# A change to a kernel

A Trainium2 kernel in raw Bass. Each change is traced through the code before it is run; then its result is given, and at the end why.

## The inputs

From the reference program:

~~~python
kernel_name = 'mk_adaln_attn_ffn_d1_seqx_r8_b8c92d'
~~~

The reference program's inputs, by name, type and shape:

~~~text
x: float32 [128, 32, 512]
cond_128: float32 [128, 128]
fside_S_0: float32 [32]
L0_cond_W0: float32 [128, 128]
L0_cond_b0: float32 [128]
L0_cond_W1: float32 [128, 128]
L0_cond_b1: float32 [128]
L0_cond_W2: float32 [128, 8]
L0_cond_b2: float32 [8]
L0_cond_weight: float32 [8, 32, 32, 1]
L0_cond_bias_k: float32 [8, 32]
L0_attn_in_proj_w: float32 [10304, 512]
L0_attn_conv_weight: float32 [6144, 4]
L0_attn_conv_bias: float32 [6144]
L0_attn_dt_bias: float32 [64]
L0_attn_A_log: float32 [64]
L0_attn_D: float32 [64]
L0_attn_norm_weight: float32 [4096]
L0_attn_out_proj_w: float32 [512, 4096]
L0_cond2_weight: float32 [32, 8, 9]
L0_cond2_c_weight: float32 [32, 128]
L0_ffn_qweight: int32 [8, 512, 16]
L0_ffn_lut4: float32 [512, 16]
L0_ffn_lut8: float32 [512, 256]
L0_ffn_bias: float32 [512]
~~~

## The kernel

This version passes the check below. Parts that the changes do not touch are left out, as marked.

~~~python
from contextlib import ExitStack
import concourse.bass as bass
from concourse import mybir
F32 = mybir.dt.float32
F32R = mybir.dt.float32r
I32 = mybir.dt.int32
U8 = mybir.dt.uint8
ALU = mybir.AluOpType
ACT = mybir.ActivationFunctionType
AX = mybir.AxisListType
ds = bass.ds
P = 128
NB, L, DM = 128, 32, 512
TOK = NB * L
BLK = 512
NBLK = TOK // BLK
TT = BLK // P
BT = P // L
KC = DM // P
H, HP, NS, G = 64, 64, 128, 8
INNER = H * HP
GN = G * NS
CONV = INNER + 2 * GN
HG = H // G
GI = INNER // G
CT = GI // P
TAPS = 4
EPS = 1e-5
NEXP = 8
NCODE = 256
OT = DM // P
NIT = G * NBLK
NW4, NW8 = 15, 17
NLOW = 16
KW = 9
R = 4
NQ = (KW - 1 + R - 1) // R + 1
XW = DM + R * (NQ - 1)
CG = 8
NSQ = P
NCBQ = KW * R
MASK_T2 = 64.0 * 64.0 * (1.0 + 2.0 ** -23)
DECAY_FLOOR = -200.0
LOGA_CAP = 85.0
PASSES = ((0, 0), (0, 1), (1, 0))
NCV = 2 + CT
NWC = NCV + CT + KC
SEGB = TT * HG * L // 512
NSTAGE = 4
PREP = 8
PROJ_BANK = (0, 1, 2, 0, 1, 2, 0, 1, 2, 0)
class Shared:
    pass
def stage1(nc, a, sh):
    with ExitStack() as ctx:
        def sb(name, shape, dt=F32):
            return ctx.enter_context(nc.sbuf_tensor(name, shape, dt))
        def sem(name):
            return ctx.enter_context(nc.semaphore(name))
        cond = sb("cond", [NB, 128])
        cond_t = sb("cond_t", [128, NB])
        cw = sb("cw", [L, 128])
        cw_t = sb("cw_t", [128, L])
        w0 = sb("w0", [128, 128])
        w1 = sb("w1", [128, 128])
        b0 = sb("b0", [128, 1])
        b1 = sb("b1", [128, 1])
        w2 = sb("w2", [128, NEXP])
        b2 = sb("b2", [NB, NEXP])
        experts = sb("experts", [NEXP, L * L])
        bias_k = sb("bias_k", [NEXP, L])
        side = sb("side", [NB, L])
        h1 = sb("h1", [128, NB])
        h2 = sb("h2", [128, NB])
        logit = sb("logit", [NB, NEXP])
        nmax = sb("nmax", [NB, 1])
        esum = sb("esum", [NB, 1])
        erec = sb("erec", [NB, 1])
        att = sb("att", [NB, NEXP])
        att_t = sb("att_t", [NEXP, NB])
        agg = sb("agg", [NB, L, L])
        aggb = sb("aggb", [NB, 2, L], F32R)
        ctxb = sb("ctxb", [NB, L])
        mix = sb("mix", [P, NBLK * TT, P])
        aggb_row = sb("aggb_row", [2, TOK], F32R)
        ones_row = sb("ones_row", [2, P], F32R)
        wdt = sb("wdt", [H, DM])
        wdt_t = sb("wdt_t", [P, 2, KC, H], F32R)
        dtb = sb("dtb", [H, 1])
        dt_t = sb("dt_t", [H, TOK])
        sp_e = sb("sp_e", [H, BLK])
        alog = sb("alog", [P, H])
        xb = [sb(f"xb{u}", [P, TT, DM]) for u in range(2)]
        ht = [sb(f"ht_out{u}", [P, 2, KC, BLK], F32R) for u in range(2)]
        qw = sb("qw", [P, OT, 8, 16], I32)
        high_bits = sb("high_bits", [P, 4, OT, DM], U8)
        hi_sum = sb("hi_sum", [P, OT, DM])
        lut4 = sb("lut4", [P, OT, NLOW])
        leaf = [sb(f"leaf4_{n}", [P, DM]) for n in range(3)]
        w4 = sb("w4", [P, OT, DM])
        p_mlp = ctx.enter_context(nc.psum_tensor("p_mlp", [P, 512], F32))
        p_agg = [ctx.enter_context(nc.psum_tensor(f"p_agg{u}", [P, 512], F32)) for u in range(2)]
        p_wdt = ctx.enter_context(nc.psum_tensor("p_wdt", [P, 512], F32))
        p_h = [ctx.enter_context(nc.psum_tensor(f"p_h{u}", [P, 512], F32)) for u in range(2)] + p_agg
        p_dt = [ctx.enter_context(nc.psum_tensor(f"p_dt{u}", [P, 512], F32)) for u in range(2)]
        s_ld = sem("s1_loaded")
        s_q = sem("s1_q_loaded")
        s_const = sem("s1_const")
        s_pe = sem("s1_pe")
        s_act = sem("s1_act")
        s_dve = sem("s1_dve")
# ... lines 112 to 120 left out
        s_dtpos = sem("s1_dtpos")
        s_dtexp = sem("s1_dtexp")
        s_dtsp = sem("s1_dtsp")
        s_dtT = sem("s1_dtT")
        s_dt = sem("s1_dt")
        s_neg = sem("s1_neg")
        s_bits = sem("s1_bits")
        s_lutx = sem("s1_lutx")
        s_w4 = sem("s1_w4")
        with nc.Block() as block:
            @block.sync
            def _(sp):
                small = [(cond[:, :], a["cond_128"]), (cw[:, :], a["L0_cond2_c_weight"]),
                         (w0[:, :], a["L0_cond_W0"]), (w1[:, :], a["L0_cond_W1"]),
                         (b0[:, :], a["L0_cond_b0"].rearrange("(p o) -> p o", o=1)),
                         (b1[:, :], a["L0_cond_b1"].rearrange("(p o) -> p o", o=1)),
                         (w2[:, :], a["L0_cond_W2"]),
                         (b2[:, :], a["L0_cond_b2"].partition_broadcast(NB)),
                         (experts[:, :], a["L0_cond_weight"].rearrange("k o i u -> k (o i u)")),
                         (bias_k[:, :], a["L0_cond_bias_k"]),
                         (side[:, :], a["fside_S_0"].partition_broadcast(NB)),
                         (wdt[:, :], a["L0_attn_in_proj_w"][INNER + CONV:INNER + CONV + H, :]),
                         (dtb[:, :], a["L0_attn_dt_bias"].rearrange("(p o) -> p o", o=1)),
                         (alog[:, :], a["L0_attn_A_log"].partition_broadcast(P))]
                for dst, src in small:
                    sp.dma_start(dst, src).then_inc(s_ld, 16)
                sh.n_small = 16 * len(small)
                x_blk = a["x"].rearrange("b i d -> (b i) d").rearrange("(j t p) d -> j p t d", t=TT, p=P)
                def load_x(j, u):
                    sp.dma_start(xb[u][:, :, :], x_blk[ds(j, 1)].rearrange("o p t d -> p (o t) d")).then_inc(s_x[u], 16)
                for u in range(2):
                    sp.sem_inc(s_hst[u], 16)
                    load_x(u, u)
                sp.wait_ge(s_dve, 11)
                sp.dma_start(sh.agg_d.rearrange("b i o -> b (i o)"), agg[:, :, :].rearrange("b i o -> b (i o)")).then_inc(s_rt, 16)
                sp.dma_start(sh.aggb_d.rearrange("h b o -> b h o"), aggb[:, :, :].bitcast(F32)).then_inc(s_rt, 16)
                sp.dma_start(sh.ctxb_d, ctxb[:, :]).then_inc(s_rt, 16)
                sp.wait_ge(s_rt, 48)
                sp.wait_ge(s_const, 4)
                agg_v = sh.agg_d.rearrange("(t c) i o -> c i t o", c=BT)
                for c in range(BT):
                    sp.dma_start(mix[c * L:(c + 1) * L, :, c * L:(c + 1) * L], agg_v[c]).then_inc(s_mix, 16)
                sp.dma_start(aggb_row[:, :].bitcast(F32), sh.aggb_d.rearrange("h b o -> h (b o)")).then_inc(s_mix, 16)
                with sp.Fori(0, NBLK // 2 - 1) as jj:
                    for u in range(2):
                        sp.wait_ge(s_hp, KC * (2 * jj + u + 1))
                        load_x(2 * jj + u + 2, u)
                        sp.wait_ge(s_lo, KC * (2 * jj + u + 1) + KC)
                        sp.dma_start(sh.h_d[ds(2 * jj + u, 1)].rearrange("o p n -> p (o n)"),
                                     ht[u][:, :, :, :].rearrange("p a k n -> p (a k n)").bitcast(F32)).then_inc(s_hst[u], 16)
                for u in range(2):
                    sp.wait_ge(s_lo, KC * (NBLK - 2 + u + 1) + KC)
                    sp.dma_start(sh.h_d[NBLK - 2 + u], ht[u][:, :, :, :].rearrange("p a k n -> p (a k n)").bitcast(F32)).then_inc(s_hst[u], 16)
                for u in range(2):
                    sp.wait_ge(s_hst[u], 16 * (NBLK // 2) + 16)
                sp.wait_ge(s_w4, NW4 * OT)
                sp.dma_start(sh.w4_d, w4[:, :, :].rearrange("p t i -> p (t i)")).then_inc(s_rt, 16)
                sp.wait_ge(s_rt, 64)
            @block.gpsimd
            def _(pool):
                q_v = a["L0_ffn_qweight"].rearrange("n (t p) w -> t p n w", p=P)
                for t in range(OT):
                    pool.dma_start(qw[:, t, :, :], q_v[t]).then_inc(s_q, 16)
                pool.dma_start(lut4[:, :, :], a["L0_ffn_lut4"].rearrange("(t p) c -> p t c", p=P)).then_inc(s_q, 16)
                pool.dma_start(sh.lut8[:, :, :], a["L0_ffn_lut8"].rearrange("(t p) c -> p t c", p=P)).then_inc(s_q, 16)
                pool.memset(sh.ident[:, :], 0.0).then_inc(s_const, 1)
                pool.memset(ones_row[:, :].bitcast(F32), 1.0).then_inc(s_const, 1)
                pool.wait_ge(s_const, 2)
                pool.affine_select(out=sh.ident[:, :], in_=sh.ident[:, :], compare_op=ALU.not_equal, fill=1.0,
                                   base=0, pattern=[[-1, P]], channel_multiplier=1).then_inc(s_const, 1)
                pool.memset(mix[:, :, :], 0.0).then_inc(s_const, 1)
                pool.iota(sh.code_no[:, :], pattern=[[1, NLOW]], base=0, channel_multiplier=0,
                          allow_small_or_imprecise_dtypes=True).then_inc(s_const, 1)
                pool.memset(sh.mask_cb[:, :], 1.0).then_inc(s_const, 1)
                pool.memset(sh.mask_gt[:, :], 1.0).then_inc(s_const, 1)
                pool.wait_ge(s_const, 7)
                n = 7
                for m, tri in ((sh.mask_cb, "le"), (sh.mask_gt, "gt")):
                    v = m[:, :].rearrange("p (c l) -> p c l", l=L)
                    sel = [(0, [[-L, BT], [0, L]], 1), (L - 1, [[L, BT], [0, L]], -1)]
                    sel.append((0, [[L, BT], [1, L]], -1) if tri == "le" else (-1, [[-L, BT], [-1, L]], 1))
                    for base, pat, cm in sel:
                        pool.affine_select(out=v, in_=v, compare_op=ALU.is_ge, fill=0.0, base=base, pattern=pat,
                                           channel_multiplier=cm).then_inc(s_const, 1)
                        n += 1
                        pool.wait_ge(s_const, n)
                pool.memset(sh.neg_half[:, :], -0.5).then_inc(s_const, 1)
                pool.memset(sh.ones[:, :], 1.0).then_inc(s_const, 1)
            @block.tensor
            def _(pe):
                pe.wait_ge(s_ld, sh.n_small)
                pe.wait_ge(s_const, 4)
                pe.transpose(p_mlp[:, 0:NB], cond[:, :], sh.ident[:, :])
                pe.transpose(p_mlp[:, NB:NB + L], cw[:, :], sh.ident[0:L, 0:L]).then_inc(s_pe, 1)
                for k in range(KC):
                    ins = pe.transpose(p_wdt[:, k * H:(k + 1) * H], wdt[:, k * P:(k + 1) * P], sh.ident[0:H, 0:H])
                ins.then_inc(s_pe, 1)
                pe.wait_ge(s_dve, 2)
                pe.matmul(p_mlp[:, 160:160 + L], cond_t[:, :], cw_t[:, :], start=True, stop=True).then_inc(s_pe, 1)
                pe.matmul(p_mlp[:, 256:256 + NB], w0[:, :], cond_t[:, :], start=True, stop=True).then_inc(s_pe, 1)
                pe.wait_ge(s_act, 2)
                pe.matmul(p_mlp[:, 384:384 + NB], w1[:, :], h1[:, :], start=True, stop=True).then_inc(s_pe, 1)
                pe.wait_ge(s_act, 3)
                pe.matmul(p_mlp[:, 192:192 + NEXP], h2[:, :], w2[:, :], start=True, stop=True).then_inc(s_pe, 1)
                pe.wait_ge(s_dve, 7)
                pe.transpose(p_agg[0][0:NEXP, 0:NB], att[:, :], sh.ident[:, :]).then_inc(s_pe, 1)
                pe.wait_ge(s_dve, 8)
                for u in range(2):
                    pe.matmul(p_agg[u][:, :], att_t[:, :], experts[:, u * 512:(u + 1) * 512], start=True, stop=True)
                pe.matmul(p_mlp[:, 208:208 + L], att_t[:, :], bias_k[:, :], start=True, stop=True).then_inc(s_pe, 1)
                pe.wait_ge(s_mix, 16 * (BT + 1))
                with pe.Fori(0, NBLK // 2) as jj:
                    def mix_chunk(u, k):
                        j = 2 * jj + u
                        pe.wait_ge(s_lo, KC * j + k + 1)
                        for t in range(TT):
                            pe.matmul(p_h[k][:, t * P:(t + 1) * P], xb[u][:, t, k * P:(k + 1) * P],
                                      mix[:, ds(TT * j + t, 1), :].rearrange("p o n -> p (o n)"),
                                      start=(t == 0), stop=False, skip_group_check=True)
                        pe.matmul(p_h[k][:, :], ones_row[:, :], aggb_row[:, ds(BLK * j, BLK)],
                                  start=False, stop=True, skip_group_check=True).then_inc(s_hp, 1)
                    def dt_block(u):
                        j = 2 * jj + u
                        pe.wait_ge(s_lo, KC * (j + 1) + KC)
                        pe.wait_ge(s_dtpos, j + 1)
                        for n, (l, r) in enumerate(PASSES):
                            for k in range(KC):
                                ins = pe.matmul(p_dt[u][0:H, :], wdt_t[:, l, k, :], ht[u][:, r, k, :],
                                                start=(n == 0 and k == 0), stop=(n == 2 and k == KC - 1))
                        ins.then_inc(s_dtp, 1)
                    pe.wait_ge(s_x[0], 16 * jj + 16)
                    for k in range(KC):
                        mix_chunk(0, k)
                    pe.wait_ge(s_x[1], 16 * jj + 16)
                    mix_chunk(1, 0)
                    mix_chunk(1, 1)
                    dt_block(0)
                    mix_chunk(1, 2)
                    mix_chunk(1, 3)
                    dt_block(1)
                pe.wait_ge(s_dtpos, NBLK + 2)
                for j in range(NBLK):
                    pe.wait_ge(s_dtsp, j + 2)
                    pe.wait_ge(s_dt, j + 1)
                    for t in range(TT):
                        ins = pe.transpose(p_dt[j % 2][:, t * H:(t + 1) * H], dt_t[:, j * BLK + t * P:j * BLK + (t + 1) * P], sh.ident[0:H, 0:H])
                    ins.then_inc(s_dtT, 1)
            @block.scalar
            def _(act):
                act.wait_ge(s_pe, 2)
                act.activation(wdt_t[:, 0, :, :].rearrange("p k h -> p (k h)"), p_wdt[:, 0:KC * H], ACT.Copy).then_inc(s_act, 1)
                act.wait_ge(s_pe, 4)
                act.activation(h1[:, :], p_mlp[:, 256:256 + NB], ACT.Gelu, bias=b0[:, :]).then_inc(s_act, 1)
                act.wait_ge(s_pe, 5)
                act.activation(h2[:, :], p_mlp[:, 384:384 + NB], ACT.Gelu, bias=b1[:, :]).then_inc(s_act, 1)
                act.wait_ge(s_dve, 5)
                act.activation(att[:, :], logit[:, :], ACT.Exp, bias=nmax[:, :], accum_out=esum[:, :]).then_inc(s_act, 1)
                act.wait_ge(s_const, 15)
                act.activation(sh.mask_gtr[:, :], sh.mask_gt[:, :], ACT.Copy).then_inc(s_neg, 1)
                act.wait_ge(s_neg, 2)
                act.activation(sh.neg_a[:, :], alog[:, :], ACT.Exp).then_inc(s_neg, 1)
                def softplus_log(j, u):
                    act.wait_ge(s_dtp, j + 1)
                    act.wait_ge(s_dtsp, j + 1)
                    act.activation(sp_e[:, :], p_dt[u][0:H, :], ACT.Abs, bias=dtb[:, :]).then_inc(s_dtabs, 1)
                    act.wait_ge(s_dtabs, j + 1)
                    act.activation(sp_e[:, :], sp_e[:, :], ACT.Exp, scale=-1.0).then_inc(s_dtexp, 1)
                    act.wait_ge(s_dtexp, 2 * j + 1)
                    act.activation(sp_e[:, :], sp_e[:, :], ACT.Ln, bias=1.0).then_inc(s_dtexp, 1)
                def high_pair(jj, first):
                    for u in range(2):
                        act.wait_ge(s_hst[u], 16 * jj + 16)
                        act.wait_ge(s_dtpos, 2 * jj + u + 1)
                        for k in range(KC):
                            act.wait_ge(s_hp, KC * (2 * jj + u) + k + 1)
                            act.activation(ht[u][:, 0, k, :], p_h[k][:, :], ACT.Copy).then_inc(s_hi, 1)
                        if not (first and u == 0):
                            softplus_log(2 * jj + u - 1, 1 - u)
                high_pair(0, True)
                with act.Fori(1, NBLK // 2) as jj:
                    high_pair(jj, False)
                softplus_log(NBLK - 1, 1)
            @block.vector
            def _(dve):
                qbyte = qw[:, :, :, :].rearrange("p t n w -> p (t n w)").bitcast(U8).rearrange(
                    "p (t n w k) -> p n t w k", t=OT, n=8, k=4)
                def take_bits(first, last):
                    for half, planes in enumerate((sh.low_bits, high_bits)):
                        for s in range(first, last):
                            ins = dve.tensor_scalar(planes[:, :, :, :].rearrange("p n t (w s) -> p n t w s", s=32)[:, :, :, :, s],
                                                    qbyte[:, 4 * half:4 * half + 4, :, :, s // 8], s % 8, 1,
                                                    ALU.logical_shift_right, ALU.bitwise_and)
                    ins.then_inc(s_bits, 1)
                dve.sem_inc(s_lo, KC)
                dve.sem_inc(s_dtpos, 2)
                dve.sem_inc(s_dtsp, 1)
                dve.sem_inc(s_dt, 2)
                dve.wait_ge(s_pe, 1)
                dve.tensor_copy(cond_t[:, :], p_mlp[:, 0:NB]).then_inc(s_dve, 1)
                dve.tensor_copy(cw_t[:, :], p_mlp[:, NB:NB + L]).then_inc(s_dve, 1)
                dve.wait_ge(s_act, 1)
                dve.tensor_tensor(wdt_t[:, 1, :, :].rearrange("p k h -> p (k h)"), p_wdt[:, 0:KC * H],
                                  wdt_t[:, 0, :, :].rearrange("p k h -> p (k h)").bitcast(F32), ALU.subtract).then_inc(s_dve, 1)
                dve.wait_ge(s_q, 16 * (OT + 2))
                take_bits(0, 14)
                dve.wait_ge(s_pe, 6)
                dve.tensor_tensor(logit[:, :], p_mlp[:, 192:192 + NEXP], b2[:, :], ALU.add).then_inc(s_dve, 1)
                dve.wait_ge(s_dve, 4)
                dve.tensor_reduce(nmax[:, :], logit[:, :], axis=AX.X, op=ALU.max, negate=True).then_inc(s_dve, 1)
                dve.wait_ge(s_act, 4)
                dve.reciprocal(erec[:, :], esum[:, :]).then_inc(s_dve, 1)
                dve.wait_ge(s_dve, 6)
                dve.tensor_scalar(att[:, :], att[:, :], erec[:, :], None, ALU.mult).then_inc(s_dve, 1)
                dve.wait_ge(s_pe, 7)
                dve.tensor_copy(att_t[:, :], p_agg[0][0:NEXP, 0:NB]).then_inc(s_dve, 1)
                take_bits(14, 32)
                dve.wait_ge(s_pe, 8)
                for u in range(2):
                    half = L // 2
                    dve.tensor_copy(agg[:, :, u * half:(u + 1) * half].rearrange("b i o -> b o i"),
                                    p_agg[u][:, :].rearrange("b (o i) -> b o i", i=L))
                dve.tensor_copy(aggb[:, 0, :], p_mlp[:, 208:208 + L]).then_inc(s_dve, 1)
                dve.tensor_tensor(ctxb[:, :], p_mlp[:, 160:160 + L], side[:, :], ALU.add).then_inc(s_dve, 1)
                dve.wait_ge(s_dve, 9)
                dve.tensor_tensor(aggb[:, 1, :], p_mlp[:, 208:208 + L], aggb[:, 0, :].bitcast(F32), ALU.subtract).then_inc(s_dve, 1)
                dve.wait_ge(s_ld, sh.n_small)
                dve.wait_ge(s_neg, 1)
                dve.tensor_scalar(alog[:, :], alog[:, :], LOGA_CAP, None, ALU.min).then_inc(s_neg, 1)
                for lut in (lut4, sh.lut8):
                    pair = lut[:, :, :].rearrange("p t (c u) -> p t c u", u=2).bitcast(I32)
                    dve.tensor_tensor(pair[:, :, :, 1], pair[:, :, :, 1], pair[:, :, :, 0], ALU.bitwise_xor).then_inc(s_lutx, 1)
                dve.wait_ge(s_bits, 2)
                dve.tensor_scalar(sh.mask0[:, :, :], sh.low_bits[:, 0, :, :], -1.0, None, ALU.mult).then_inc(s_bits, 1)
                dve.scalar_tensor_tensor(hi_sum[:, :, :], high_bits[:, 1, :, :], 2.0, high_bits[:, 0, :, :],
                                         ALU.mult, ALU.add).then_inc(s_bits, 1)
                for b in (2, 3):
                    dve.wait_ge(s_bits, 2 + b)
                    dve.scalar_tensor_tensor((hi_sum if b == 2 else sh.hi)[:, :, :], high_bits[:, b, :, :], float(1 << b), hi_sum[:, :, :],
                                             ALU.mult, ALU.add).then_inc(s_bits, 1)
                dve.wait_ge(s_const, 15)
                dve.tensor_reduce(sh.mask_le[:, :], sh.mask_cb[:, :].rearrange("p (c l) -> p l c", l=L), axis=AX.X,
                                  op=ALU.add).then_inc(s_bits, 1)
                dve.wait_ge(s_neg, 3)
                dve.tensor_scalar(sh.neg_a[:, :], sh.neg_a[:, :], -1.0, None, ALU.mult).then_inc(s_neg, 1)
                dve.wait_ge(s_bits, 7)
                dve.wait_ge(s_lutx, 2)
                def softplus(j, u):
                    blk = dt_t[:, ds(BLK * j, BLK)]
                    dve.wait_ge(s_dtabs, j + 1)
                    dve.tensor_scalar(blk, p_dt[u][0:H, :], dtb[:, :], 0.0, ALU.add, ALU.max).then_inc(s_dtpos, 1)
                    dve.wait_ge(s_dtexp, 2 * j + 2)
                    dve.wait_ge(s_dtpos, j + 3)
                    dve.tensor_tensor(blk, blk, sp_e[:, :], ALU.add).then_inc(s_dtsp, 1)
                def low_pair(jj):
                    def pair(n, dst, done=0):
                        if NW4 * jj + done:
                            dve.wait_ge(s_w4, NW4 * jj + done)
                        dve.tensor_scalar(dst.bitcast(I32), sh.mask0[:, jj, :], lut4[:, jj, 2 * n + 1:2 * n + 2].bitcast(I32),
                                          lut4[:, jj, 2 * n:2 * n + 1].bitcast(I32), ALU.bitwise_and, ALU.bitwise_xor).then_inc(s_w4, 1)
                    def join(b, dst, src, done):
                        dve.wait_ge(s_w4, NW4 * jj + done)
                        dve.copy_predicated(dst, sh.low_bits[:, b, jj, :], src).then_inc(s_w4, 1)
                    def low_part(u, k):
                        dve.wait_ge(s_hi, KC * (2 * jj + u) + k + 1)
                        dve.tensor_tensor(ht[u][:, 1, k, :], p_h[k][:, :], ht[u][:, 0, k, :].bitcast(F32), ALU.subtract).then_inc(s_lo, 1)
                    la, (lb, lc, ld) = w4[:, jj, :], [x[:, :] for x in leaf]
                    low_part(0, 0)
                    pair(0, la)
                    pair(1, lb)
                    low_part(0, 1)
                    pair(2, lc)
# ... lines 392 to 404 left out
                    low_part(1, 1)
                    pair(7, ld, 11)
                    low_part(1, 2)
                    join(1, lc, ld, 12)
                    low_part(1, 3)
                    join(2, lb, lc, 13)
                    softplus(2 * jj, 0)
                    join(3, la, lb, 14)
                for jj in range(NBLK // 2):
                    low_pair(jj)
                softplus(NBLK - 1, 1)
                for j in range(NBLK):
                    dve.wait_ge(s_dtT, j + 1)
                    dve.tensor_copy(sh.dt[:, TT * j:TT * (j + 1), :].rearrange("p t h -> p (t h)"), p_dt[j % 2][:, 0:TT * H]).then_inc(s_dt, 1)
                dve.wait_ge(s_neg, 4)
                dve.wait_ge(s_dt, NBLK + 2)
def stage2(nc, a, sh):
    with ExitStack() as ctx:
        def sb(name, shape, dt=F32):
            return ctx.enter_context(nc.sbuf_tensor(name, shape, dt))
        def sem(name):
            return ctx.enter_context(nc.semaphore(name))
# ... lines 427 to 453 left out
        bank = [ctx.enter_context(nc.psum_tensor(f"bank{n}", [P, 512], F32)) for n in range(8)]
        XT, SEG, CB, YB, OUT, SSQ, NEXT = (3, 4), (5, 7), 6, (6, 7), (2, 3, 4, 5), 6, (5, 1)
# ... lines 456 to 499 left out
        NCP, NDP = 6, 3
        NPJ = NCV + CT
        with nc.Block() as block:
# ... lines 503 to 506 left out
            def load_conv_params(g, queue):
                for lo, n, c0 in ((0, 1, INNER + g * NS), (1, 1, INNER + GN + g * NS), (2, CT, g * GI)):
                    queue.dma_start(cvw[:, lo:lo + n, :], cw[ds(c0, n * P), :].rearrange("(c p) k -> p c k", p=P)).then_inc(s_cvp, 16)
                    queue.dma_start(cvb[:, lo:lo + n], cb[ds(c0, n * P), :].rearrange("(c p) o -> p (c o)", p=P)).then_inc(s_cvp, 16)
            def load_d_norm(g, queue):
# ... lines 512 to 592 left out
            def _(pool):
                pool.sem_inc(s_segr, 2)
                with pool.Fori(0, NIT) as it:
                    for half in range(2):
                        pool.wait_ge(s_adt, 4 * it + 3 + half)
                        pool.wait_ge(s_seg, SEGB * it + SEGB)
                        pool.tensor_tensor(segr[:, half, :, :], adts[:, half, :].bitcast(F32).unsqueeze(2).to_broadcast([P, TT * HG, L]),
                                           sh.mask_le[:, :].unsqueeze(1).to_broadcast([P, TT * HG, L]), ALU.mult).then_inc(s_segr, 1)
                    pool.wait_ge(s_rv, it + 2)
                    pool.tensor_tensor(r[:, :], rv[:, :], sh.neg_half[:, 0:TT], ALU.pow).then_inc(s_r, 1)
# ... lines 603 to 787 left out
                            def pair(n, dst, done):
                                w8_step(done)
                                dve.tensor_scalar(dst.bitcast(I32), sh.mask0[:, wt_tile, :], lut8[:, ds(NLOW * it + 2 * n + 1, 1)],
                                                  lut8[:, ds(NLOW * it + 2 * n, 1)], ALU.bitwise_and, ALU.bitwise_xor).then_inc(s_w8, 1)
                            def join(b, dst, src, done=None):
                                if done is not None:
                                    w8_step(done)
                                    dve.sem_inc(s_w8go, 1)
                                dve.copy_predicated(dst, sh.low_bits[:, b, wt_tile, :], src).then_inc(s_w8, 1)
# ... lines 797 to 903 left out
def stage3(nc, a, sh, out):
    with ExitStack() as ctx:
        def sb(name, shape, dt=F32):
            return ctx.enter_context(nc.sbuf_tensor(name, shape, dt))
        def sem(name):
            return ctx.enter_context(nc.semaphore(name))
# ... lines 910 to 914 left out
        ctxb = sb("ctx_all", [P, TOK])
        bias = sb("bias", [P, DM])
# ... lines 917 to 926 left out
        p_cv = [ctx.enter_context(nc.psum_tensor(f"p_cv{u}", [P, 512], F32)) for u in range(2)]
        p_ss = [ctx.enter_context(nc.psum_tensor(f"p_ss{u}", [P, 512], F32)) for u in range(2)]
        p_y = [[ctx.enter_context(nc.psum_tensor(f"p_y{u}{q}", [P, 512], F32)) for q in range(2)] for u in range(2)]
# ... lines 930 to 1084 left out
            def _(act):
                w_v = a["L0_cond2_weight"].rearrange("(q o) i k -> q i o k", o=CG)
                for s in range(R // 2, R):
                    for q in range(L // CG):
                        lo = s * L + q * CG
                        act.dma_start(cbn[lo:lo + CG, :, :], w_v[q]).then_inc(s_cbn, 16)
                n = 0
                for q in (1, 0):
                    for r in range(R):
                        act.wait_ge(s_wps, n + 1)
                        act.activation(wq[:, q, 0, r, :], p_tr[n % 4][:, :], ACT.Copy).then_inc(s_whi, 1)
                        n += 1
                with act.Fori(0, NBLK) as j:
                    for t in range(TT):
                        act.wait_ge(s_x3, TT * j + t + 3)
                        act.wait_ge(s_y, TT * j + t + 1)
                        act.activation(x3t[:, 0, t, :, :], x3[t % 2][:, :, :], ACT.Copy).then_inc(s_x3hi, 1)
                        act.wait_ge(s_sqs, TT * j + t + 1)
                        act.activation(sq[t % 2][:, :, :], x3[t % 2][:, :, :], ACT.Square).then_inc(s_sq, 1)
# ... lines 1104 to 1175 left out
def build(nc, a, out):
    sh = Shared()
    with ExitStack() as ctx:
        def sb(name, shape, dt=F32):
            return ctx.enter_context(nc.sbuf_tensor(name, shape, dt))
        ctx.enter_context(nc.allow_non_contiguous_dma(reason="parameters laid out by channel, a few KB"))
        sh.ident = sb("ident", [P, P])
        sh.ones = sb("ones", [P, P])
        sh.w8 = sb("w8", [P, OT, DM])
        attn = ctx.enter_context(ExitStack())
        def sb2(name, shape, dt=F32):
            return attn.enter_context(nc.sbuf_tensor(name, shape, dt))
        sh.mask_cb = sb2("mask_cb", [P, P])
        sh.mask_gt = sb2("mask_gt", [P, P])
        sh.mask_gtr = sb2("mask_gtr", [P, P], F32R)
        sh.mask_le = sb2("mask_le", [P, L])
        sh.neg_half = sb2("neg_half", [P, TT])
        sh.code_no = sb2("code_no", [P, NLOW])
        sh.dt = sb2("dt_all", [P, TOK // P, H])
        sh.neg_a = sb2("neg_a", [P, H])
        sh.mask0 = sb2("mask0", [P, OT, DM], I32)
        sh.low_bits = sb2("low_bits", [P, 4, OT, DM], U8)
        sh.hi = sb2("hi_code", [P, OT, DM], U8)
        sh.lut8 = sb2("lut8", [P, OT, NCODE])
        sh.h_d = nc.dram_tensor("h_d", (NBLK, P, 2 * KC * BLK), F32).ap()
        sh.acc_d = nc.dram_tensor("acc_d", (TOK, DM), F32).ap()
        sh.agg_d = nc.dram_tensor("agg_d", (NB, L, L), F32).ap()
        sh.aggb_d = nc.dram_tensor("aggb_d", (2, NB, L), F32).ap()
        sh.ctxb_d = nc.dram_tensor("ctxb_d", (NB, L), F32).ap()
        sh.wt_d = nc.dram_tensor("wt_d", (G, NWC, P, 2 * KC * P), F32).ap()
        sh.w4_d = nc.dram_tensor("w4_d", (P, OT * DM), F32).ap()
# ... lines 1207 to 1210 left out
_INS = ["x", "cond_128", "fside_S_0", "L0_cond_W0", "L0_cond_b0", "L0_cond_W1", "L0_cond_b1", "L0_cond_W2", "L0_cond_b2",
# ... lines 1212 to 1214 left out
def kernel(**inputs):
# ... lines 1216 to 1220 left out
    for name in _INS:
        v = np.ascontiguousarray(inputs[name])
        arrays[f"in_{name}"] = v
        aps[name] = nc.dram_tensor(f"in_{name}", v.shape, mybir.dt.from_np(v.dtype), kind="ExternalInput").ap()
    out = nc.dram_tensor("out_0", (NB, L, DM), F32, kind="ExternalOutput").ap()
# ... lines 1226 to 1229 left out
~~~

## The check

Each version is built for the chip and then run in the instruction-level simulator with its race detector on. The run must end, and the outputs must be finite and agree with the reference within bounds. A version can fail by a data race, a semaphore race, a deadlock, NaN or inf, wrong values, a read of memory that it has not written, or a refusal by the build. The simulator fills memory that was never written with NaN and refuses most reads of bytes that still belong to an earlier tile.

## Change 1, to the kernel above

~~~diff
--- before.py
+++ after.py
@@ -48,6 +48,7 @@
 SEGB = TT * HG * L // 512
 NSTAGE = 4
 PREP = 8
+NLD, NLD2 = 10, 4
 PROJ_BANK = (0, 1, 2, 0, 1, 2, 0, 1, 2, 0)
 class Shared:
     pass
@@ -93,8 +94,8 @@
         xb = [sb(f"xb{u}", [P, TT, DM]) for u in range(2)]
         ht = [sb(f"ht_out{u}", [P, 2, KC, BLK], F32R) for u in range(2)]
         qw = sb("qw", [P, OT, 8, 16], I32)
-        high_bits = sb("high_bits", [P, 4, OT, DM], U8)
-        hi_sum = sb("hi_sum", [P, OT, DM])
+        bits = sb("bits", [P, 8, OT, DM], U8)
+        byte_ones = sb("byte_ones", [P, 4], U8)
         lut4 = sb("lut4", [P, OT, NLOW])
         leaf = [sb(f"leaf4_{n}", [P, DM]) for n in range(3)]
         w4 = sb("w4", [P, OT, DM])
@@ -103,7 +104,9 @@
         p_wdt = ctx.enter_context(nc.psum_tensor("p_wdt", [P, 512], F32))
         p_h = [ctx.enter_context(nc.psum_tensor(f"p_h{u}", [P, 512], F32)) for u in range(2)] + p_agg
         p_dt = [ctx.enter_context(nc.psum_tensor(f"p_dt{u}", [P, 512], F32)) for u in range(2)]
+        p_dtT = [p_mlp, p_wdt]
         s_ld = sem("s1_loaded")
+        s_ld2 = sem("s1_loaded_later")
         s_q = sem("s1_q_loaded")
         s_const = sem("s1_const")
         s_pe = sem("s1_pe")
@@ -127,31 +130,25 @@
         s_bits = sem("s1_bits")
         s_lutx = sem("s1_lutx")
         s_w4 = sem("s1_w4")
+        s_plane = sem("s1_plane")
+        def by_position(plane):
+            return plane.rearrange("p t (w s k) -> p t w k s", s=8, k=4)
         with nc.Block() as block:
             @block.sync
             def _(sp):
-                small = [(cond[:, :], a["cond_128"]), (cw[:, :], a["L0_cond2_c_weight"]),
-                         (w0[:, :], a["L0_cond_W0"]), (w1[:, :], a["L0_cond_W1"]),
-                         (b0[:, :], a["L0_cond_b0"].rearrange("(p o) -> p o", o=1)),
-                         (b1[:, :], a["L0_cond_b1"].rearrange("(p o) -> p o", o=1)),
-                         (w2[:, :], a["L0_cond_W2"]),
-                         (b2[:, :], a["L0_cond_b2"].partition_broadcast(NB)),
-                         (experts[:, :], a["L0_cond_weight"].rearrange("k o i u -> k (o i u)")),
-                         (bias_k[:, :], a["L0_cond_bias_k"]),
-                         (side[:, :], a["fside_S_0"].partition_broadcast(NB)),
-                         (wdt[:, :], a["L0_attn_in_proj_w"][INNER + CONV:INNER + CONV + H, :]),
-                         (dtb[:, :], a["L0_attn_dt_bias"].rearrange("(p o) -> p o", o=1)),
-                         (alog[:, :], a["L0_attn_A_log"].partition_broadcast(P))]
-                for dst, src in small:
+                for dst, src in ((cond[:, :], a["cond_128"]), (w0[:, :], a["L0_cond_W0"]),
+                                 (b0[:, :], a["L0_cond_b0"].rearrange("(p o) -> p o", o=1)),
+                                 (w1[:, :], a["L0_cond_W1"]),
+                                 (b1[:, :], a["L0_cond_b1"].rearrange("(p o) -> p o", o=1)),
+                                 (w2[:, :], a["L0_cond_W2"])):
                     sp.dma_start(dst, src).then_inc(s_ld, 16)
-                sh.n_small = 16 * len(small)
                 x_blk = a["x"].rearrange("b i d -> (b i) d").rearrange("(j t p) d -> j p t d", t=TT, p=P)
                 def load_x(j, u):
                     sp.dma_start(xb[u][:, :, :], x_blk[ds(j, 1)].rearrange("o p t d -> p (o t) d")).then_inc(s_x[u], 16)
                 for u in range(2):
                     sp.sem_inc(s_hst[u], 16)
                     load_x(u, u)
-                sp.wait_ge(s_dve, 11)
+                sp.wait_ge(s_dve, 10)
                 sp.dma_start(sh.agg_d.rearrange("b i o -> b (i o)"), agg[:, :, :].rearrange("b i o -> b (i o)")).then_inc(s_rt, 16)
                 sp.dma_start(sh.aggb_d.rearrange("h b o -> b h o"), aggb[:, :, :].bitcast(F32)).then_inc(s_rt, 16)
                 sp.dma_start(sh.ctxb_d, ctxb[:, :]).then_inc(s_rt, 16)
@@ -178,17 +175,17 @@
                 sp.wait_ge(s_rt, 64)
             @block.gpsimd
             def _(pool):
+                pool.memset(sh.ident[:, :], 0.0).then_inc(s_const, 1)
+                pool.wait_ge(s_const, 1)
+                pool.affine_select(out=sh.ident[:, :], in_=sh.ident[:, :], compare_op=ALU.not_equal, fill=1.0,
+                                   base=0, pattern=[[-1, P]], channel_multiplier=1).then_inc(s_const, 1)
+                pool.memset(ones_row[:, :].bitcast(F32), 1.0).then_inc(s_const, 1)
+                pool.memset(mix[:, :, :], 0.0).then_inc(s_const, 1)
                 q_v = a["L0_ffn_qweight"].rearrange("n (t p) w -> t p n w", p=P)
                 for t in range(OT):
                     pool.dma_start(qw[:, t, :, :], q_v[t]).then_inc(s_q, 16)
                 pool.dma_start(lut4[:, :, :], a["L0_ffn_lut4"].rearrange("(t p) c -> p t c", p=P)).then_inc(s_q, 16)
                 pool.dma_start(sh.lut8[:, :, :], a["L0_ffn_lut8"].rearrange("(t p) c -> p t c", p=P)).then_inc(s_q, 16)
-                pool.memset(sh.ident[:, :], 0.0).then_inc(s_const, 1)
-                pool.memset(ones_row[:, :].bitcast(F32), 1.0).then_inc(s_const, 1)
-                pool.wait_ge(s_const, 2)
-                pool.affine_select(out=sh.ident[:, :], in_=sh.ident[:, :], compare_op=ALU.not_equal, fill=1.0,
-                                   base=0, pattern=[[-1, P]], channel_multiplier=1).then_inc(s_const, 1)
-                pool.memset(mix[:, :, :], 0.0).then_inc(s_const, 1)
                 pool.iota(sh.code_no[:, :], pattern=[[1, NLOW]], base=0, channel_multiplier=0,
                           allow_small_or_imprecise_dtypes=True).then_inc(s_const, 1)
                 pool.memset(sh.mask_cb[:, :], 1.0).then_inc(s_const, 1)
@@ -206,30 +203,39 @@
                         pool.wait_ge(s_const, n)
                 pool.memset(sh.neg_half[:, :], -0.5).then_inc(s_const, 1)
                 pool.memset(sh.ones[:, :], 1.0).then_inc(s_const, 1)
+                pool.memset(byte_ones[:, :], 1).then_inc(s_const, 1)
             @block.tensor
             def _(pe):
-                pe.wait_ge(s_ld, sh.n_small)
-                pe.wait_ge(s_const, 4)
+                pe.wait_ge(s_ld, 16 * NLD)
+                pe.wait_ge(s_const, 2)
                 pe.transpose(p_mlp[:, 0:NB], cond[:, :], sh.ident[:, :])
                 pe.transpose(p_mlp[:, NB:NB + L], cw[:, :], sh.ident[0:L, 0:L]).then_inc(s_pe, 1)
+                pe.wait_ge(s_dve, 2)
+                pe.matmul(p_mlp[:, 256:256 + NB], w0[:, :], cond_t[:, :], start=True, stop=True).then_inc(s_pe, 1)
+                pe.matmul(p_mlp[:, 160:160 + L], cond_t[:, :], cw_t[:, :], start=True, stop=True).then_inc(s_pe, 1)
+                pe.wait_ge(s_act, 1)
+                pe.matmul(p_mlp[:, 384:384 + NB], w1[:, :], h1[:, :], start=True, stop=True).then_inc(s_pe, 1)
+                pe.wait_ge(s_act, 2)
+                pe.matmul(p_mlp[:, 192:192 + NEXP], h2[:, :], w2[:, :], start=True, stop=True).then_inc(s_pe, 1)
+                pe.wait_ge(s_dve, 6)
+                pe.transpose(p_agg[0][0:NEXP, 0:NB], att[:, :], sh.ident[:, :]).then_inc(s_pe, 1)
+                pe.wait_ge(s_dve, 7)
+                for u in range(2):
+                    pe.matmul(p_agg[u][:, :], att_t[:, :], experts[:, u * 512:(u + 1) * 512], start=True, stop=True)
+                pe.matmul(p_mlp[:, 208:208 + L], att_t[:, :], bias_k[:, :], start=True, stop=True).then_inc(s_pe, 1)
+                pe.wait_ge(s_ld2, 16 * NLD2)
                 for k in range(KC):
                     ins = pe.transpose(p_wdt[:, k * H:(k + 1) * H], wdt[:, k * P:(k + 1) * P], sh.ident[0:H, 0:H])
                 ins.then_inc(s_pe, 1)
-                pe.wait_ge(s_dve, 2)
-                pe.matmul(p_mlp[:, 160:160 + L], cond_t[:, :], cw_t[:, :], start=True, stop=True).then_inc(s_pe, 1)
-                pe.matmul(p_mlp[:, 256:256 + NB], w0[:, :], cond_t[:, :], start=True, stop=True).then_inc(s_pe, 1)
-                pe.wait_ge(s_act, 2)
-                pe.matmul(p_mlp[:, 384:384 + NB], w1[:, :], h1[:, :], start=True, stop=True).then_inc(s_pe, 1)
-                pe.wait_ge(s_act, 3)
-                pe.matmul(p_mlp[:, 192:192 + NEXP], h2[:, :], w2[:, :], start=True, stop=True).then_inc(s_pe, 1)
-                pe.wait_ge(s_dve, 7)
-                pe.transpose(p_agg[0][0:NEXP, 0:NB], att[:, :], sh.ident[:, :]).then_inc(s_pe, 1)
-                pe.wait_ge(s_dve, 8)
-                for u in range(2):
-                    pe.matmul(p_agg[u][:, :], att_t[:, :], experts[:, u * 512:(u + 1) * 512], start=True, stop=True)
-                pe.matmul(p_mlp[:, 208:208 + L], att_t[:, :], bias_k[:, :], start=True, stop=True).then_inc(s_pe, 1)
                 pe.wait_ge(s_mix, 16 * (BT + 1))
-                with pe.Fori(0, NBLK // 2) as jj:
+                pe.wait_ge(s_dve, 11)
+                def turn_dt(j, u):
+                    pe.wait_ge(s_dtsp, j + 2)
+                    pe.wait_ge(s_dt, j + 1)
+                    for t in range(TT):
+                        ins = pe.transpose(p_dtT[u][:, t * H:(t + 1) * H], dt_t[:, ds(j * BLK + t * P, P)], sh.ident[0:H, 0:H])
+                    ins.then_inc(s_dtT, 1)
+                def pair_of_blocks(jj, first):
                     def mix_chunk(u, k):
                         j = 2 * jj + u
                         pe.wait_ge(s_lo, KC * j + k + 1)
@@ -255,26 +261,37 @@
                     mix_chunk(1, 0)
                     mix_chunk(1, 1)
                     dt_block(0)
+                    if not first:
+                        turn_dt(2 * jj - 2, 0)
                     mix_chunk(1, 2)
                     mix_chunk(1, 3)
                     dt_block(1)
-                pe.wait_ge(s_dtpos, NBLK + 2)
-                for j in range(NBLK):
-                    pe.wait_ge(s_dtsp, j + 2)
-                    pe.wait_ge(s_dt, j + 1)
-                    for t in range(TT):
-                        ins = pe.transpose(p_dt[j % 2][:, t * H:(t + 1) * H], dt_t[:, j * BLK + t * P:j * BLK + (t + 1) * P], sh.ident[0:H, 0:H])
-                    ins.then_inc(s_dtT, 1)
+                    if not first:
+                        turn_dt(2 * jj - 1, 1)
+                pair_of_blocks(0, True)
+                for jj in range(1, NBLK // 2):
+                    pair_of_blocks(jj, False)
+                turn_dt(NBLK - 2, 0)
+                turn_dt(NBLK - 1, 1)
             @block.scalar
             def _(act):
+                for dst, src in ((cw[:, :], a["L0_cond2_c_weight"]), (b2[:, :], a["L0_cond_b2"].partition_broadcast(NB)),
+                                 (experts[:, :], a["L0_cond_weight"].rearrange("k o i u -> k (o i u)")),
+                                 (bias_k[:, :], a["L0_cond_bias_k"])):
+                    act.dma_start(dst, src).then_inc(s_ld, 16)
+                for dst, src in ((side[:, :], a["fside_S_0"].partition_broadcast(NB)),
+                                 (wdt[:, :], a["L0_attn_in_proj_w"][INNER + CONV:INNER + CONV + H, :]),
+                                 (dtb[:, :], a["L0_attn_dt_bias"].rearrange("(p o) -> p o", o=1)),
+                                 (alog[:, :], a["L0_attn_A_log"].partition_broadcast(P))):
+                    act.dma_start(dst, src).then_inc(s_ld2, 16)
                 act.wait_ge(s_pe, 2)
+                act.activation(h1[:, :], p_mlp[:, 256:256 + NB], ACT.Gelu, bias=b0[:, :]).then_inc(s_act, 1)
+                act.wait_ge(s_pe, 4)
+                act.activation(h2[:, :], p_mlp[:, 384:384 + NB], ACT.Gelu, bias=b1[:, :]).then_inc(s_act, 1)
+                act.wait_ge(s_dve, 4)
+                act.activation(att[:, :], logit[:, :], ACT.Exp, bias=nmax[:, :], accum_out=esum[:, :]).then_inc(s_act, 1)
+                act.wait_ge(s_pe, 8)
                 act.activation(wdt_t[:, 0, :, :].rearrange("p k h -> p (k h)"), p_wdt[:, 0:KC * H], ACT.Copy).then_inc(s_act, 1)
-                act.wait_ge(s_pe, 4)
-                act.activation(h1[:, :], p_mlp[:, 256:256 + NB], ACT.Gelu, bias=b0[:, :]).then_inc(s_act, 1)
-                act.wait_ge(s_pe, 5)
-                act.activation(h2[:, :], p_mlp[:, 384:384 + NB], ACT.Gelu, bias=b1[:, :]).then_inc(s_act, 1)
-                act.wait_ge(s_dve, 5)
-                act.activation(att[:, :], logit[:, :], ACT.Exp, bias=nmax[:, :], accum_out=esum[:, :]).then_inc(s_act, 1)
                 act.wait_ge(s_const, 15)
                 act.activation(sh.mask_gtr[:, :], sh.mask_gt[:, :], ACT.Copy).then_inc(s_neg, 1)
                 act.wait_ge(s_neg, 2)
@@ -296,20 +313,26 @@
                             act.activation(ht[u][:, 0, k, :], p_h[k][:, :], ACT.Copy).then_inc(s_hi, 1)
                         if not (first and u == 0):
                             softplus_log(2 * jj + u - 1, 1 - u)
+                act.wait_ge(s_bits, 1)
+                for b in (1, 2, 3):
+                    act.activation(sh.low_bits[:, b, :, :].rearrange("p t (w k s) -> p t w k s", s=8, k=4), by_position(bits[:, b, :, :]),
+                                   ACT.Copy).then_inc(s_plane, 1)
                 high_pair(0, True)
                 with act.Fori(1, NBLK // 2) as jj:
                     high_pair(jj, False)
                 softplus_log(NBLK - 1, 1)
+                act.wait_ge(s_bits, 6)
+                act.activation(sh.hi[:, :, :].rearrange("p t (w k s) -> p t w k s", s=8, k=4), by_position(bits[:, 4, :, :]),
+                               ACT.Copy).then_inc(s_plane, 1)
             @block.vector
             def _(dve):
-                qbyte = qw[:, :, :, :].rearrange("p t n w -> p (t n w)").bitcast(U8).rearrange(
-                    "p (t n w k) -> p n t w k", t=OT, n=8, k=4)
-                def take_bits(first, last):
-                    for half, planes in enumerate((sh.low_bits, high_bits)):
-                        for s in range(first, last):
-                            ins = dve.tensor_scalar(planes[:, :, :, :].rearrange("p n t (w s) -> p n t w s", s=32)[:, :, :, :, s],
-                                                    qbyte[:, 4 * half:4 * half + 4, :, :, s // 8], s % 8, 1,
-                                                    ALU.logical_shift_right, ALU.bitwise_and)
+                bit_words = bits[:, :, :, :].rearrange("p n t i -> p (n t i)").bitcast(I32)
+                WORDS = OT * DM // 4
+                def take_bits():
+                    v = bit_words.rearrange("p (n t w s) -> p n t w s", n=8, t=OT, s=8)
+                    for s in range(8):
+                        ins = dve.tensor_scalar(v[:, :, :, :, s], qw[:, :, :, :].rearrange("p t n w -> p n t w"), s,
+                                                byte_ones[:, :].bitcast(I32), ALU.logical_shift_right, ALU.bitwise_and)
                     ins.then_inc(s_bits, 1)
                 dve.sem_inc(s_lo, KC)
                 dve.sem_inc(s_dtpos, 2)
@@ -318,52 +341,63 @@
                 dve.wait_ge(s_pe, 1)
                 dve.tensor_copy(cond_t[:, :], p_mlp[:, 0:NB]).then_inc(s_dve, 1)
                 dve.tensor_copy(cw_t[:, :], p_mlp[:, NB:NB + L]).then_inc(s_dve, 1)
-                dve.wait_ge(s_act, 1)
-                dve.tensor_tensor(wdt_t[:, 1, :, :].rearrange("p k h -> p (k h)"), p_wdt[:, 0:KC * H],
-                                  wdt_t[:, 0, :, :].rearrange("p k h -> p (k h)").bitcast(F32), ALU.subtract).then_inc(s_dve, 1)
-                dve.wait_ge(s_q, 16 * (OT + 2))
-                take_bits(0, 14)
+                dve.wait_ge(s_pe, 5)
+                dve.tensor_tensor(logit[:, :], p_mlp[:, 192:192 + NEXP], b2[:, :], ALU.add).then_inc(s_dve, 1)
+                dve.wait_ge(s_dve, 3)
+                dve.tensor_reduce(nmax[:, :], logit[:, :], axis=AX.X, op=ALU.max, negate=True).then_inc(s_dve, 1)
+                dve.wait_ge(s_act, 3)
+                dve.reciprocal(erec[:, :], esum[:, :]).then_inc(s_dve, 1)
+                dve.wait_ge(s_dve, 5)
+                dve.tensor_scalar(att[:, :], att[:, :], erec[:, :], None, ALU.mult).then_inc(s_dve, 1)
                 dve.wait_ge(s_pe, 6)
-                dve.tensor_tensor(logit[:, :], p_mlp[:, 192:192 + NEXP], b2[:, :], ALU.add).then_inc(s_dve, 1)
-                dve.wait_ge(s_dve, 4)
-                dve.tensor_reduce(nmax[:, :], logit[:, :], axis=AX.X, op=ALU.max, negate=True).then_inc(s_dve, 1)
-                dve.wait_ge(s_act, 4)
-                dve.reciprocal(erec[:, :], esum[:, :]).then_inc(s_dve, 1)
-                dve.wait_ge(s_dve, 6)
-                dve.tensor_scalar(att[:, :], att[:, :], erec[:, :], None, ALU.mult).then_inc(s_dve, 1)
+                dve.tensor_copy(att_t[:, :], p_agg[0][0:NEXP, 0:NB]).then_inc(s_dve, 1)
+                dve.wait_ge(s_ld2, 16 * NLD2)
                 dve.wait_ge(s_pe, 7)
-                dve.tensor_copy(att_t[:, :], p_agg[0][0:NEXP, 0:NB]).then_inc(s_dve, 1)
-                take_bits(14, 32)
-                dve.wait_ge(s_pe, 8)
                 for u in range(2):
                     half = L // 2
                     dve.tensor_copy(agg[:, :, u * half:(u + 1) * half].rearrange("b i o -> b o i"),
                                     p_agg[u][:, :].rearrange("b (o i) -> b o i", i=L))
                 dve.tensor_copy(aggb[:, 0, :], p_mlp[:, 208:208 + L]).then_inc(s_dve, 1)
                 dve.tensor_tensor(ctxb[:, :], p_mlp[:, 160:160 + L], side[:, :], ALU.add).then_inc(s_dve, 1)
-                dve.wait_ge(s_dve, 9)
+                dve.wait_ge(s_dve, 8)
                 dve.tensor_tensor(aggb[:, 1, :], p_mlp[:, 208:208 + L], aggb[:, 0, :].bitcast(F32), ALU.subtract).then_inc(s_dve, 1)
-                dve.wait_ge(s_ld, sh.n_small)
+                dve.wait_ge(s_act, 4)
+                dve.tensor_tensor(wdt_t[:, 1, :, :].rearrange("p k h -> p (k h)"), p_wdt[:, 0:KC * H],
+                                  wdt_t[:, 0, :, :].rearrange("p k h -> p (k h)").bitcast(F32), ALU.subtract).then_inc(s_dve, 1)
                 dve.wait_ge(s_neg, 1)
                 dve.tensor_scalar(alog[:, :], alog[:, :], LOGA_CAP, None, ALU.min).then_inc(s_neg, 1)
+                dve.wait_ge(s_q, 16 * (OT + 2))
                 for lut in (lut4, sh.lut8):
                     pair = lut[:, :, :].rearrange("p t (c u) -> p t c u", u=2).bitcast(I32)
                     dve.tensor_tensor(pair[:, :, :, 1], pair[:, :, :, 1], pair[:, :, :, 0], ALU.bitwise_xor).then_inc(s_lutx, 1)
-                dve.wait_ge(s_bits, 2)
-                dve.tensor_scalar(sh.mask0[:, :, :], sh.low_bits[:, 0, :, :], -1.0, None, ALU.mult).then_inc(s_bits, 1)
-                dve.scalar_tensor_tensor(hi_sum[:, :, :], high_bits[:, 1, :, :], 2.0, high_bits[:, 0, :, :],
-                                         ALU.mult, ALU.add).then_inc(s_bits, 1)
-                for b in (2, 3):
-                    dve.wait_ge(s_bits, 2 + b)
-                    dve.scalar_tensor_tensor((hi_sum if b == 2 else sh.hi)[:, :, :], high_bits[:, b, :, :], float(1 << b), hi_sum[:, :, :],
-                                             ALU.mult, ALU.add).then_inc(s_bits, 1)
-                dve.wait_ge(s_const, 15)
+                dve.wait_ge(s_const, 16)
+                take_bits()
+                dve.wait_ge(s_bits, 1)
+                dve.tensor_scalar(sh.mask0[:, :, :].rearrange("p t (w k s) -> p t w k s", s=8, k=4), by_position(bits[:, 0, :, :]), -1.0, None,
+                                  ALU.mult).then_inc(s_bits, 1)
+                def join_high_bits():
+                    for b in (5, 6, 7):
+                        plane = bit_words[:, b * WORDS:(b + 1) * WORDS]
+                        ins = dve.tensor_scalar(plane, plane, b - 4, None, ALU.logical_shift_left)
+                    ins.then_inc(s_bits, 1)
+                    dve.wait_ge(s_bits, 4)
+                    for b in (4, 6):
+                        plane = bit_words[:, b * WORDS:(b + 1) * WORDS]
+                        ins = dve.tensor_tensor(plane, plane, bit_words[:, (b + 1) * WORDS:(b + 2) * WORDS], ALU.bitwise_or)
+                    ins.then_inc(s_bits, 1)
+                    dve.wait_ge(s_bits, 5)
+                    plane = bit_words[:, 4 * WORDS:5 * WORDS]
+                    dve.tensor_tensor(plane, plane, bit_words[:, 6 * WORDS:7 * WORDS], ALU.bitwise_or).then_inc(s_bits, 1)
                 dve.tensor_reduce(sh.mask_le[:, :], sh.mask_cb[:, :].rearrange("p (c l) -> p l c", l=L), axis=AX.X,
                                   op=ALU.add).then_inc(s_bits, 1)
                 dve.wait_ge(s_neg, 3)
                 dve.tensor_scalar(sh.neg_a[:, :], sh.neg_a[:, :], -1.0, None, ALU.mult).then_inc(s_neg, 1)
-                dve.wait_ge(s_bits, 7)
+                dve.wait_ge(s_bits, 3)
                 dve.wait_ge(s_lutx, 2)
+                dve.wait_ge(s_plane, 3)
+                def keep_dt(j):
+                    dve.wait_ge(s_dtT, j + 1)
+                    dve.tensor_copy(sh.dt[:, TT * j:TT * (j + 1), :].rearrange("p t h -> p (t h)"), p_dtT[j % 2][:, 0:TT * H]).then_inc(s_dt, 1)
                 def softplus(j, u):
                     blk = dt_t[:, ds(BLK * j, BLK)]
                     dve.wait_ge(s_dtabs, j + 1)
@@ -385,6 +419,8 @@
                         dve.tensor_tensor(ht[u][:, 1, k, :], p_h[k][:, :], ht[u][:, 0, k, :].bitcast(F32), ALU.subtract).then_inc(s_lo, 1)
                     la, (lb, lc, ld) = w4[:, jj, :], [x[:, :] for x in leaf]
                     low_part(0, 0)
+                    if jj > 1:
+                        keep_dt(2 * jj - 3)
                     pair(0, la)
                     pair(1, lb)
                     low_part(0, 1)
@@ -405,6 +441,8 @@
                     low_part(1, 1)
                     pair(7, ld, 11)
                     low_part(1, 2)
+                    if jj:
+                        keep_dt(2 * jj - 2)
                     join(1, lc, ld, 12)
                     low_part(1, 3)
                     join(2, lb, lc, 13)
@@ -412,10 +450,11 @@
                     join(3, la, lb, 14)
                 for jj in range(NBLK // 2):
                     low_pair(jj)
+                join_high_bits()
+                keep_dt(NBLK - 3)
                 softplus(NBLK - 1, 1)
-                for j in range(NBLK):
-                    dve.wait_ge(s_dtT, j + 1)
-                    dve.tensor_copy(sh.dt[:, TT * j:TT * (j + 1), :].rearrange("p t h -> p (t h)"), p_dt[j % 2][:, 0:TT * H]).then_inc(s_dt, 1)
+                keep_dt(NBLK - 2)
+                keep_dt(NBLK - 1)
                 dve.wait_ge(s_neg, 4)
                 dve.wait_ge(s_dt, NBLK + 2)
 def stage2(nc, a, sh):
~~~

### Trace

**Step 1. Hunks in order.**
- Constants: `NLD, NLD2 = 10, 4`.
- Buffers: `high_bits` and `hi_sum` go; `bits` [P,8,4,512] U8 and `byte_ones` [P,4] come.
- PSUM and semaphores: `p_dtT = [p_mlp, p_wdt]`; `s_ld2`, `s_plane`; view `by_position`.
- Sync: six small loads on `s_ld`; the `s_dve` wait is now 10.
- Pool: ident first, DMAs later, `byte_ones` as `s_const` 16.
- PE: prologue reordered, `s_pe` renumbered; `turn_dt` moved into the pair loop, which is unrolled.
- ACT: eight loads; new order; three plane copies; a last copy into `sh.hi`.
- DVE: `take_bits` on words, `join_high_bits`, `keep_dt`, new `s_dve` and `s_bits` counts.

**Step 2. Load counts.** `s_ld` gets 6 from SP and 4 from ACT, 10·16 = 160 = `16 * NLD`, the full total, so no partial DMA can meet it. `s_ld2` gets 4·16 = 64. DVE reads `b2` after `s_pe` 5, which follows PE's `s_ld` wait. ACT uses `dtb` and `alog` after `s_pe` 8, which follows `pe.wait_ge(s_ld2, ...)`. DVE waits on `s_ld2` before `side`.

**Step 3. Pool.** ident memset 1, select 2, ones_row 3, mix 4, iota 5, masks 6 and 7, six selects to 13, neg_half 14, ones 15, byte_ones 16. PE waits 2 for ident, SP waits 4 for mix, DVE waits 16 before `take_bits`. The first wait, `pool.wait_ge(s_const, 1)`, covers the memset that the select reads.

**Step 4. Prologue counts.** `s_pe`: transposes 1, w0 2, ctx 3, w1 4, logits 5, att 6, bias_k 7, wdt 8. `s_act`: h1 1, h2 2, att 3, wdt hi 4. `s_dve`: cond_t 1, cw_t 2, logit 3, nmax 4, erec 5, att 6, att_t 7, aggb hi 8, ctxb 9, aggb lo 10, wdt lo 11. Each wait names the producer's number: ACT `s_dve` 4 for nmax, PE 6 and 7, SP 10, PE 11 before the loop. No cycle appears.

**Step 5. PSUM bank of `p_mlp`.** It is one 2 KiB bank. PE now runs
`pe.matmul(p_mlp[:, 256:256 + NB], w0 ...).then_inc(s_pe, 1)` (2), then at once
`pe.matmul(p_mlp[:, 160:160 + L], cond_t ...).then_inc(s_pe, 1)` (3).
ACT does `act.wait_ge(s_pe, 2)` and reads `p_mlp[:, 256:256 + NB]` for the Gelu. Does anything order matmul 3 against that read? PE's next wait, `pe.wait_ge(s_act, 1)`, stands after matmul 3. ACT's wait is met by matmul 2 alone. Nothing orders them.
The bytes are disjoint (columns 160 to 191 against 256 to 383), but all 128 partitions of the same bank are used by both. The Trainium skill's PSUM page says that a TensorE write and a ScalarE access to one bank × quadrant at once is a `PSUM_COLLISION`, disjoint columns included, and that guarding goes by bank. The old order had 160 first and 256 second, with ACT waiting for 4, so both writes preceded the read. The swap removed that. This is an open conflict.

**Step 6. Other uses of that bank.** Matmul 4 waits `s_act` 1; matmul 5 waits `s_act` 2; DVE reads logits after 5, and PE writes bias_k only after `s_dve` 7. DVE reads after `s_pe` 7, while PE writes `p_wdt`, another bank. ACT reads `p_wdt` after 8 and DVE after `s_act` 4. These are ordered.

**Step 7. Bit planes.** 4096 words = 8·4·16·8. For s, `(word >> s) & 0x01010101` puts bit 8k+s in byte k, stored at w·32 + 4s + k; `by_position` reads it out as w·32 + 8k + s, the original place. The free dims t, w, k, s number four. The integer pointer scalar passes as raw bits per the Trainium skill. `byte_ones` is written before `s_const` 16. `bits` is 16384 B, replacing 8192 + 8192; `byte_ones` adds 4.

**Step 8. High bits.** `s_bits`: take 1, mask0 2, mask_le 3, shifts 4, ORs 5, last OR 6. Shifts of 1, 2 and 3 on planes 5, 6 and 7 stay within bytes; 4|5, 6|7, then 4|6 give the code. ACT reads planes 1 to 3 only, and `s_plane` 3 precedes the joins that read `low_bits`. `low_bits[:, 0]` is no longer written; the printed reads of bit 0 use `mask0`, and the calls of `join` in stage 2 are left out.

**Step 9. Moved transposes.** NBLK = 8. `turn_dt(j)` waits `s_dtsp` j+2, the value after softplus j, and `s_dt` j+1, the value after keep j−2. jj=1: turn 0 then 1; keep 0. jj=2: keep 1 first, whose turn is the last thing in pair 1, then turn 2 and keep 2 after `low_part(1, 2)`. jj=3: keep 3, keep 4. Tail: keep 5, softplus 7, keep 6, keep 7, `s_dt` = 10 = NBLK+2. The call softplus(2jj−1) inside `low_pair` is in left-out lines; its unchanged position precedes no printed new wait that needs it earlier. No deadlock is seen, and `p_dt` is not reused, so the removed `s_dtpos` wait is not needed.

**Step 10. The end of stage 1.** The new ACT copy into `sh.hi` raises `s_plane` to 4. The only wait on `s_plane` is DVE's 3, before the loop. Other final results have explicit waits, among them `s_neg` 4, `s_dt` NBLK+2, `s_w4`, `s_rt`. If the block's exit does not drain ACT, stage 2 may read `sh.hi`, or reuse the space of `bits`, with no order against this copy. The printed lines do not show what the exit does, so this is a second, weaker suspicion of the same class.

**Step 11. Weighing.** Counts, arithmetic, shapes and rotation of the dt banks close. Two orders stay open: PE's ctx matmul against ACT's first Gelu read in bank `p_mlp`, met very early and free of any wait on every schedule, and the unawaited `sh.hi` copy. Forecast: the race detector reports a PSUM bank conflict on `p_mlp` first. The doubt is whether it judges disjoint columns of one bank by possible or by actual overlap.

Verdict before the run: it fails with a data race (chance of passing: 23 in 100).

### Result

The version failed with a data race.

~~~text
PsumBankConflict: PSUM bank conflict (core 0): Activation READ(p_mlp) and the earlier PE WRITE(p_mlp) both use PSUM bank 0, partitions 0-31, and nothing orders them: the earlier instruction is PE instruction #4 and engine Activation is only synchronized with PE instructions through #3.
Prior Instruction I-171 :  PE Matmult out=[dt.float32@p_mlp_set+160:[[512, 128], [1, 32]]] in=[dt.float32@cw_t_set:[[32, 128], [1, 32]], dt.float32@cond_t_set:[[128, 128], [1, 128]]] start_tensor_calc=True stop_tensor_calc=True tile_size=(128, 128) tile_position=(0, 0)  update:S[s1_pe]++1
Current Instruction I-560 : ACT Activation wait:S[s1_pe]>=2 out=[dt.float32@h1_set:[[128, 128], [1, 128]]] in=[dt.float32@p_mlp_set+256:[[512, 128], [1, 128]], dt.float32@b0_set:[[1, 128], [1, 1]], 1, 0] func=ActivationFunctionType.Gelu  update:S[s1_act]++1
~~~

## Trying a fix

Step 5 found this: I-171 is the `p_mlp+160` matmul raising `s_pe` to 3, and I-560 the Gelu waiting for only 2. The Gelu must wait for 3. Step 10's unawaited `sh.hi` copy gets a final wait for `s_plane` 4.

~~~diff
--- before.py
+++ after.py
@@ -285,5 +285,5 @@
                                  (alog[:, :], a["L0_attn_A_log"].partition_broadcast(P))):
                     act.dma_start(dst, src).then_inc(s_ld2, 16)
-                act.wait_ge(s_pe, 2)
+                act.wait_ge(s_pe, 3)
                 act.activation(h1[:, :], p_mlp[:, 256:256 + NB], ACT.Gelu, bias=b0[:, :]).then_inc(s_act, 1)
                 act.wait_ge(s_pe, 4)
@@ -325,4 +325,5 @@
                 act.activation(sh.hi[:, :, :].rearrange("p t (w k s) -> p t w k s", s=8, k=4), by_position(bits[:, 4, :, :]),
                                ACT.Copy).then_inc(s_plane, 1)
+                act.wait_ge(s_plane, 4)
             @block.vector
             def _(dve):
~~~

With the wait at 3, both matmuls precede the Gelu, and PE's later write to the bank waits for `s_act` 1. PE reaches 3 without ACT's Gelu, so no cycle arises. `s_plane` gets 3 + 1 = 4 increments, all from ACT, so the last wait is met. No count or space changes. The remaining risk is a later fault hidden so far, in the bit planes, the moved transposes or left-out lines. Chance of passing: 83 in 100.

The patched version passed the check.

The run confirms the forecast: the check passes, and no hidden fault showed; the patched version was not run on a chip. The higher wait cures the fault. It gives up the overlap of the first Gelu with the matmul into column 160, which is the overlap that the bank forbids. Issuing that matmul after `pe.wait_ge(s_act, 1)` would let the Gelu keep its wait for 2 without renumbering; that version was not run. The added wait for `s_plane` 4 was not tested alone, so the run does not prove it necessary. Neither the messages nor the printed lines show that the `sh.hi` copy was unordered, since the block's exit is not printed.

## Why change 1 failed

The deciding rule stands on the Trainium skill's PSUM page: accesses from two engines are kept apart by bank and 32-partition quadrant, not by column. Before the change, column 160 was written first and ACT waited for `s_pe` 4, the later `w0` matmul, so both writes came before the Gelu.

A chip would be exposed too: the same page reports error 1004 and mostly wrong read data when a TensorE write meets a ScalarE read. Whether the two overlap in time here is not run.

The trace in hindsight. The forecast was right, and step 5 decided it. A clause is false: step 8 says that ACT reads planes 1 to 3 only. That holds for the three early copies; ACT's last copy reads `bits[:, 4, :, :]`, after `s_bits` 6, which follows the last OR. The slip does not touch the verdict. The result settles the doubt in step 11: the checker objects to disjoint columns of one bank when nothing orders the accesses. Step 10's weaker suspicion, the unawaited ACT copy into `sh.hi`, rested on the unseen behaviour of the block's exit and stays open. In step 9, the words that `p_dt` is not reused hold only for the moved transposes: `dt_block` still writes it in every pair, behind its own `s_dtpos` wait. Step 9 leaned in part on left-out lines for `softplus(2jj−1)`, and step 8 left the `join` calls of stage 2 open.

To carry over. When matmuls that share a PSUM bank are reordered and their semaphore counts renumbered, check each access by another engine against every matmul that writes the same bank and 32-partition quadrant: one of the two must have finished before the other starts, even where their columns are disjoint.
